# A change to a kernel

A Trainium2 kernel in raw Bass. Each change is traced through the code before it is run; then its result is given, and at the end why.

## The inputs

From the reference program:

~~~python
kernel_name = 'mk_vit_tower_d2_tok_img768_r4_fd49d6'
~~~

The reference program's inputs, by name, type and shape:

~~~text
x: float32 [8, 3, 64, 64]
L0_tok_W0: float32 [64, 48]
L0_tok_b0: float32 [64]
L0_tok_W1: float32 [64, 192]
L0_tok_b1: float32 [64]
L0_tok_W2: float32 [64, 768]
L0_tok_b2: float32 [64]
L0_tok_Wf: float32 [192, 192]
L0_tok_bf: float32 [192]
L0_tok_idx0: int32 [4096]
L0_tok_idx1: int32 [1024]
L0_tok_idx2: int32 [256]
L0_attn_w_in: float32 [576, 192]
L0_attn_w_out: float32 [192, 192]
L0_ffn_router_w: float32 [8, 192]
L0_ffn_w1: float32 [8, 192, 768]
L0_ffn_w2: float32 [8, 768, 192]
L1_attn_W_attn: float32 [192, 576]
L1_attn_b_attn: float32 [576]
L1_attn_P_q: float32 [192, 96]
L1_attn_P_k: float32 [192, 96]
L1_attn_P_v: float32 [192, 96]
L1_attn_W_back: float32 [96, 192]
L1_attn_W_proj: float32 [192, 192]
L1_attn_b_proj: float32 [192]
L1_ffn_Wr: float32 [8, 192]
L1_ffn_W1: float32 [8, 768, 192]
L1_ffn_b1: float32 [8, 768]
L1_ffn_W2: float32 [8, 192, 768]
L1_ffn_b2: float32 [8, 192]
L1_ffn_sW1: float32 [768, 192]
L1_ffn_sb1: float32 [768]
L1_ffn_sW2: float32 [192, 768]
L1_ffn_sb2: float32 [192]
~~~

## The kernel

This version passes the check below. Parts that the changes do not touch are left out, as marked.

~~~python
import concourse.bass as bass
import numpy as np
from concourse import mybir
from contextlib import ExitStack
F32 = mybir.dt.float32
BF16 = mybir.dt.bfloat16
F16 = mybir.dt.float16
I32 = mybir.dt.int32
U32 = mybir.dt.uint32
U8 = mybir.dt.uint8
ALU = mybir.AluOpType
ACT = mybir.ActivationFunctionType
AX = mybir.AxisListType
B, CH, IMG = 8, 3, 64
S, D = 256, 192
T = B * S
P = 128
NT = T // P
DC = D // 2
GP = 16
EMB = 64
H = 12
HD0 = D // H
DK = 96
HD1 = DK // H
E, FF = 8, 768
# ... lines 27 to 34 left out
    def __init__(self, eng, sem, turn=None, each=0):
        self.eng, self.sem, self.n, self.turn, self.each = eng, sem, 0, turn, each
# ... lines 37 to 42 left out
class Core:
    def __init__(self, nc, ctx):
        self.nc, self.ctx, self.sems, self.kept, self.done = nc, ctx, [], [], []
        self.h = self.sb("h", [P, NT, D], F32)
        self.ident = self.sb("ident", [P, P], F32)
# ... lines 48 to 50 left out
        self.scale = self.sb("scale", [P, 6], F32)
# ... lines 52 to 54 left out
    def sb(self, name, shape, dt=F32, ctx=None, side="left"):
        return (ctx or self.ctx).enter_context(self.nc.sbuf_tensor(name, shape, dt, side=side))
    def ps(self, name, shape, dt=F32, ctx=None):
        return (ctx or self.ctx).enter_context(self.nc.psum_tensor(name, shape, dt))
    def sem(self, name):
        self.sems.append(self.nc.alloc_semaphore(name))
        return self.sems[-1]
    def lasting(self, name):
        self.kept.append(self.nc.alloc_semaphore(name))
# ... lines 64 to 71 left out
    def reuse_semaphores(self, last=False):
# ... lines 73 to 77 left out
MATRICES = ("m0_w1", "m0_w2", "m1_w1", "m1_w2", "sh_w1", "sh_w2")
class Weigher:
    def __init__(self, c, a, tag, first, last, ctx, buffers=3, stage=None, places=None, pieces=None, early=0, shared=0):
        self.c, self.a, self.first, self.last = c, a, first, last
# ... lines 82 to 91 left out
        src = self.a[MATRICES[m]][e]
        rows, width = src.shape
        return self.places[self.place[n]][0:rows, 0:width], src, self.c.peaks[0:rows, m, e:e + 1]
    def load(self, sp, first=0, last=None):
# ... lines 96 to 104 left out
        src, _, out = self.piece(n)
        self.wait_staged(act, n)
        act.activation(src, src, ACT.Abs, accum_out=out).then_inc(self.weighed, 1)
    def weigh(self, dve, n):
        src, _, out = self.piece(n)
        self.wait_staged(dve, n)
        self.c.nc.vector.tensor_reduce(out, src, AX.X, ALU.max, apply_absolute_value=True)\
# ... lines 112 to 124 left out
        src, _, out = self.in_turn(i, q)
        dve.wait_ge(self.staged[q], i * 16 + 16)
        self.c.nc.vector.tensor_reduce(out, src, AX.X, ALU.max, apply_absolute_value=True)\
# ... lines 128 to 140 left out
        scale, unscale = self.c.scale[:, m], self.c.unscale[:, m]
# ... lines 142 to 146 left out
class Pieces:
    WIDTH = (2 * FF, FC * D)
    COUNT = 2 * E
# ... lines 150 to 163 left out
        self.high, self.low, self.framed, self.differed, self.lowered = (
            c.lasting(f"m0_{n}") for n in ("high", "low", "framed", "differed", "lowered"))
# ... lines 166 to 177 left out
        before = [m for m in range(n) if self.PLACE[m] == self.PLACE[n]]
# ... lines 179 to 183 left out
        ident = self.c.ident
# ... lines 185 to 188 left out
    def split_high(self, act, n):
        src, hi, lo, scale = self.piece(n)
        act.wait_ge(self.staged[self.PLACE[n]], 16 * self.PLACE[0:n + 1].count(self.PLACE[n]))
        act.activation(hi, src, ACT.Identity, scale=scale).then_inc(self.high, 1)
    def difference(self, pe, n, banks):
        src, hi, lo, scale = self.piece(n)
# ... lines 195 to 205 left out
        src, hi, lo, scale = self.piece(n)
# ... lines 207 to 209 left out
    def split_low(self, dve, n):
        src, hi, lo, scale = self.piece(n)
        dve.wait_ge(self.high, n + 1)
        self.c.nc.vector.scalar_tensor_tensor(lo, src, scale, hi, ALU.mult, ALU.subtract).then_inc(self.low, 1)
# ... lines 214 to 246 left out
def embed(c, a, scratch, out, proj, xnT, vf, views, scale_of, weigher):
    nc = c.nc
    XS = 4096.0
    EACH = 6
# ... lines 251 to 259 left out
        r0 = rest[:, T + pixels:T + pixels + 2 * B * EMB].rearrange("p (a b f) -> p a b f", a=2, b=B)
# ... lines 261 to 291 left out
        ordered, zeroed, cleared = c.sem("tok_ordered"), c.sem("tok_zeroed"), c.sem("tok_cleared")
        turned, kept, summed, shifted, planted, mixed, zkept, hkept, fused, measured = (
            c.sem(n) for n in ("tok_turned", "tok_kept", "tok_summed", "tok_shifted", "tok_planted", "tok_mixed",
                               "tok_zkept", "tok_hkept", "tok_fused", "tok_measured"))
        folded, wkept, sown, bkept, zset, crossed, widened, raised = (
            c.sem(f"tok_{n}") for n in ("folded", "wkept", "sown", "bkept", "zset", "crossed", "widened", "raised"))
        lower, upper = c.sem("tok_lower"), c.sem("tok_upper")
        chain = c.sem("tok_chain")
# ... lines 300 to 524 left out
                def take(i, m0, m1):
                    for m in range(m0, m1):
                        n = i * EACH + m
                        act.wait_ge(multiplied, n + 1)
                        if m < 4:
                            act.activation(qk_of(i, m), po[0:DC, n % 4, :].rearrange("p (b t) -> p b t", b=4), ACT.Copy,
                                           scale=1.0 / XS).then_inc(taken, 1)
                        else:
                            act.activation(v_of(i, m - 4), pair(po[:, n % 4]), ACT.Copy, scale=1.0 / XS)\
                               .then_inc(taken, 1)
# ... lines 535 to 752 left out
def attention0(c, a, scratch, out, proj, pieces, held):
# ... lines 754 to 756 left out
    with ExitStack() as s:
# ... lines 758 to 761 left out
        flat = room[:].rearrange("p b w -> p (b w)").bitcast(BF16)
# ... lines 763 to 771 left out
        with ExitStack() as s1:
# ... lines 773 to 800 left out
            NR, COUNT, LAST = 6, B * H * 2, 8
# ... lines 802 to 810 left out
            with ExitStack() as s2:
# ... lines 812 to 816 left out
                def score(pe, n, k, padded=None):
                    g, img = n % 3, k % B
                    if img < PADDED:
                        if img and padded:
                            pe.wait_ge(padded, 2 * img)
                        for qt in range(2):
                            for j in range(4):
                                r0, t0 = 32 * j, img * S
                                last = nc.tensor.matmul(pp[:, n % 2, j, qt * S:(qt + 1) * S],
                                                        pad[r0:r0 + HD0, g, t0 + qt * P:t0 + (qt + 1) * P],
                                                        pad[r0:r0 + HD0, 3 + g, t0:t0 + S], start=True, stop=True)
                        return last
                    load = k // B * LOADED + img - PADDED
                    if g == 0:
                        pe.wait_ge(loaded_heads[load % 2], 16 * (load // 2 + 1))
                    for j in range(4):
                        h = 4 * g + j
                        for qt in range(2):
                            last = nc.tensor.matmul(pp[:, n % 2, j, qt * S:(qt + 1) * S],
                                                    qkb[:, load % 2, h, qt * P:(qt + 1) * P],
                                                    qkb[:, load % 2, H + h, :], start=True, stop=True)
                    return last
                scored, read, chain, peaked, reduced, xrounded, lifted, padded, rounded, stored = (
                    c.sem(f"a0m_{n}") for n in ("scored", "read", "chain", "peaked", "reduced", "xrounded", "lifted",
                                                "padded", "rounded", "stored"))
                scored_again = c.sem("a0s_scored")
                with nc.Block(no_gpsimd_drain=True) as block:
# ... lines 844 to 872 left out
                    def _(act):
                        def pad_image(img):
                            t0 = img * S
# ... lines 876 to 883 left out
                        def round_image(img):
                            t0 = img * S
# ... lines 886 to 1041 left out
            with ExitStack() as s2:
# ... lines 1043 to 1046 left out
                vnow = c.sb("a0_vnow", [P, 2, 2, D], BF16, s2)
                copied = c.sem("a0c_copied")
                mxc = c.sb("a0_mxc", [P, B], F32, s2)
                pt = c.ps("a0_pt", [P, 3, 2, 2, S], F32, s2)
                pc = c.ps("a0_pc", [P, 2, 512], F32, s2)
                shifted = c.sem("a0c_shifted")
                raised, rounded, mixed = ([c.sem(f"a0c_{n}{j}") for j in range(3)]
                                          for n in ("raised", "rounded", "mixed"))
                taken = (c.sem("a0c_taken0"), c.sem("a0c_taken1"))
# ... lines 1056 to 1059 left out
                with nc.Block(no_gpsimd_drain=True) as block:
# ... lines 1061 to 1066 left out
                    def _(pe):
# ... lines 1068 to 1081 left out
                        def mix(i, n):
                            j, par = n % 3, n // 6
                            pe.wait_ge(rounded[j], i * 4 + n // 3 + 1)
                            if n % 6 == 0:
                                pe.wait_ge(copied, i * 2 + par + 1)
                                pe.wait_ge(taken[par], i)
                            for k in range(2):
                                h = 2 * (n % 6) + k
                                for qt in range(2):
                                    for kt in range(2):
                                        last = nc.tensor.matmul(
                                            pc[:, par, qt * D + h * HD0:qt * D + (h + 1) * HD0],
                                            at[:, j, k, kt, qt * P:(qt + 1) * P],
                                            vnow[:, par, kt, h * HD0:(h + 1) * HD0],
                                            start=(kt == 0), stop=(kt == 1))
                            last.then_inc(mixed[j], 1)
                        def turn(i, ahead):
                            for n in range(12):
                                if n + 3 < ahead:
                                    shift(i, n + 3)
                                mix(i, n)
# ... lines 1103 to 1115 left out
                    def _(act):
                        def turn(i):
                            for n in range(12):
                                j = n % 3
                                act.wait_ge(shifted, i * 12 + n + 1)
                                act.wait_ge(rounded[j], i * 4 + n // 3)
                                act.activation(e[:, j], pt[:, j], ACT.Exp, scale=col["s_s"]).then_inc(raised[j], 1)
# ... lines 1123 to 1126 left out
                    def _(dve):
                        v = nc.vector
                        def take(i, par):
                            for j in range(3):
                                dve.wait_ge(mixed[j], i * 4 + 2 * par + 2)
                            v.tensor_reduce(mxc[:, bass.ds(i * 2 + par, 1)], pc[:, par, 0:2 * D], AX.X, ALU.max,
                                            apply_absolute_value=True).then_inc(measured, 1)
                            v.tensor_copy(ctx0[:, bass.ds(i * 4 + 2 * par, 2), :],
                                          pc[:, par, 0:2 * D].rearrange("p (t d) -> p t d", t=2))\
                             .then_inc(taken[par], 1)
                        def fetch(i, par):
                            v.tensor_copy(vnow[:, par], vi[:, bass.ds(i * 4 + 2 * par, 2), :]).then_inc(copied, 1)
                        def turn(i, first=False, last=False):
                            for n in range(12):
                                j = n % 3
                                dve.wait_ge(raised[j], i * 4 + n // 3 + 1)
                                dve.wait_ge(mixed[j], i * 4 + n // 3)
                                v.tensor_scalar(at[:, j], e[:, j], MAGIC, MAGIC, ALU.add, ALU.subtract)\
                                 .then_inc(rounded[j], 1)
                                if n % 6 == 4:
                                    weigher.weigh_turn(dve, i, n // 6)
                                if n == 2 and not first:
                                    take(i - 1, 1)
                                    fetch(i, 1)
                                if n == 8:
                                    take(i, 0)
                                    if not last:
                                        fetch(i + 1, 0)
# ... lines 1155 to 1169 left out
            with ExitStack() as s2:
# ... lines 1171 to 1185 left out
                pb = c.ps("a0_pb", [P, 2, 1024], BF16, s2)
# ... lines 1187 to 1190 left out
                chain, peaked, reduced, rounded, turned, kept, taken, multiplied, ykept, scaled, lifted, summed, \
                    middled, squared, spread, rooted, inverted, raised, rdone, back, added, measured, warmed = (
# ... lines 1193 to 1197 left out
                with nc.Block(no_gpsimd_drain=True) as block:
# ... lines 1199 to 1208 left out
                    def _(pe):
                        def turn_context(g):
                            pe.wait_ge(rounded, g + 1)
                            if g >= 2:
                                pe.wait_ge(kept, g - 1)
                            for k in range(2):
                                for j in range(4):
                                    last = nc.tensor.transpose(
                                        pb[0:DC, g % 2, (4 * k + j) * P:(4 * k + j + 1) * P],
                                        ci[:, 4 * g + j, k * DC:(k + 1) * DC], c.identb[:])
                            last.then_inc(turned, 1)
# ... lines 1220 to 1389 left out
def experts(c, a, scratch, layer, total_d, prepared=None, following=None, back=None, pieces=None):
# ... lines 1391 to 1393 left out
    BIG, SMALL = 2 * T // (2 * P), E - 1
    MAXT = BIG + SMALL
    COLS = 2 * BIG + SMALL
# ... lines 1397 to 1399 left out
    NV, PARTS = 4, 3
    xn_d = scratch["xn"]
    W = 2 * FF
    with ExitStack() as s:
# ... lines 1404 to 1419 left out
        with ExitStack() as s1:
# ... lines 1421 to 1448 left out
            own = c.sb(f"{L}_own", [P, 2, MAXT], F32, s1)
# ... lines 1450 to 1510 left out
            with nc.Block(no_gpsimd_drain=True) as block:
# ... lines 1512 to 1707 left out
                def _(dve):
# ... lines 1709 to 1773 left out
                    def gates_of():
# ... lines 1775 to 1782 left out
                        flat = gates[:].rearrange("p k t -> p (k t)")
# ... lines 1784 to 1909 left out
        with ExitStack() as s1:
# ... lines 1911 to 1918 left out
            lowered, downed, stored = ((c.sem(f"{L}f_{n}0"), c.sem(f"{L}f_{n}1"))
# ... lines 1920 to 1922 left out
            pq = pu[:, MAXT % 2]
# ... lines 1924 to 2148 left out
class Shared:
# ... lines 2150 to 2171 left out
        self.py = c.ps("sh_py", [P, 2, 512], F32, ctx)
# ... lines 2173 to 2192 left out
    def prepare(self, pool, router):
# ... lines 2194 to 2207 left out
        bias, mine, own, scale = self.bb[:, 0:D], self.bb[:, D:D + 1], self.bb[:, D + 1:D + 2], self.bb[:, D + 2:]
# ... lines 2209 to 2215 left out
    def weights_high(self, act, i):
        src, dst, scale = self.matrices[i]
        act.wait_ge(self.loaded[i], 16)
        act.activation(dst[:, 0, :], src, ACT.Identity, scale=scale).then_inc(self.whigh, 1)
    def weights_low(self, dve, i):
        src, dst, scale = self.matrices[i]
# ... lines 2222 to 2263 left out
    def high(self, act, m):
# ... lines 2265 to 2282 left out
class Halves:
    WIDTH = (2 * FF, FC * D)
    COUNT, FRONT, RAW, PARTS = 2 * E, 7, 4, 3
# ... lines 2286 to 2291 left out
        self.highs, self.scaled, self.lowered = (c.sem(f"hv_{n}") for n in ("highs", "scaled", "lowered"))
# ... lines 2293 to 2303 left out
    def high(self, act, n):
        raw, parts, scale = self.tiles(n)
# ... lines 2306 to 2310 left out
        raw, parts, scale = self.tiles(n)
        act.wait_ge(self.highs, n + 1)
        act.activation(raw, raw, ACT.Identity, scale=scale).then_inc(self.scaled, 1)
    def low(self, pool, n):
        raw, parts, scale = self.tiles(n)
# ... lines 2316 to 2323 left out
class Folded:
    PARTS = 3
# ... lines 2326 to 2340 left out
        self.wscale, self.wunscale, self.vscale, self.sscale = (wsc[:, i:i + 1] for i in range(4))
    COUNT = 16 * 7
# ... lines 2343 to 2353 left out
    def copies(self, part, m):
        rows = DC + m
        src = self.wc1[0:rows, part, m, 0:2 * DK].rearrange("p (h d) -> p h d", h=2 * H)
# ... lines 2357 to 2375 left out
    def high(self, act, pq):
        act.wait_ge(self.folded, 3)
        act.activation(self.wo[0:DK, :], pq[0:DK, 2, 0:D], ACT.Copy).then_inc(self.wfolded, 1)
# ... lines 2379 to 2382 left out
        act.wait_ge(self.cleared, 1)
        for m in range(2):
            act.wait_ge(self.whigh, m + 1)
            act.activation(self.triple(0, m), self.copies(0, m), ACT.Copy).then_inc(self.copied, 1)
        act.wait_ge(self.wfolded, 1)
        act.wait_ge(self.copied, 4)
# ... lines 2389 to 2392 left out
    def low(self, dve, pq):
# ... lines 2394 to 2402 left out
        v.tensor_reduce(self.top[:, 2:3], self.top[:, 0:2], AX.X, ALU.max).then_inc(self.wpeaked, 1)
# ... lines 2404 to 2407 left out
        v.reciprocal(wscale, wunscale).then_inc(self.wscaled, 1)
        dve.wait_ge(self.wscaled, 1)
        v.tensor_scalar(self.vscale, wunscale, 1.0 / 4096.0, None, ALU.mult)
        v.tensor_scalar(self.sscale, wunscale, wunscale, 2.0 ** 20 / float(HD1) ** 0.5, ALU.mult, ALU.mult)
        link(v.tensor_scalar(self.mask[:], self.mask[:], wscale, wscale, ALU.mult, ALU.mult))
        for m in range(2):
            dve.wait_ge(self.whigh, m + 1)
            v.scalar_tensor_tensor(self.wc1[0:DC + m, 1, m, :], pq[0:DC + m, m, 0:3 * DK], wscale[0:DC + m],
                                   self.wc1[0:DC + m, 0, m, :], ALU.mult, ALU.subtract).then_inc(self.wlow, 1)
        dve.wait_ge(self.cleared, 1)
        for m in range(2):
            dve.wait_ge(self.wlow, m + 1)
            v.tensor_copy(self.triple(1, m), self.copies(1, m)).then_inc(self.copied, 1)
        dve.wait_ge(self.copied, 4)
def attention1(c, a, scratch, weights, back):
# ... lines 2423 to 2439 stand in the diff
            with ExitStack() as s2:
                st = c.sb("a1_st", [P, NT, 6], F32, s2)
                mv = c.sb("a1_mv", [P, NT, 2], F32, s2)
                sd = c.sb("a1_sd", [P, NT], F32, s2)
                rs = c.sb("a1_rs", [P, NT], F32, s2)
                xn = c.sb("a1_xn", [P, NT, D], F32, s2)
                xs = c.sb("a1_xs", [DC + 1, 2, 2, T], F16, s2)
                him = c.sb("a1_him", [P, 3, 512], F16, s2)
                pt = c.ps("a1_pt", [P, 4, 512], F32, s2)
                pq = c.ps("a1_pq", [P, 4, 512], F32, s2)
                (cleared, spread, rooted, normed, turned, xhigh, xlow, multiplied, masked, kept, vkept, chain) = (
# ... lines 2451 to 2454 left out
                EACH = 2 * GROUPS + 1
# ... lines 2456 to 2459 left out
                with nc.Block(no_gpsimd_drain=True) as block:
                    @block.sync
                    def _(sp):
                        for n in range(4):
                            halves.fetch(sp, n)
                        weigher.load(sp)
                        for n in range(Halves.FRONT - 1):
                            halves.store(sp, n)
                            halves.fetch(sp, n + 4)
                    @block.gpsimd
                    def _(pool):
# ... lines 2471 to 2478 stand in the diff
                    @block.tensor
                    def _(pe):
                        def turn_rows(g):
                            pe.wait_ge(normed, 2 * g + 2)
                            if g >= 4:
                                pe.wait_ge(xlow, g - 3)
                            for k in range(2):
                                for j in range(2):
                                    last = nc.tensor.transpose(
                                        pt[0:DC, g % 4, k * S + j * P:k * S + (j + 1) * P],
                                        xn[:, 2 * g + j, k * DC:(k + 1) * DC], c.ident[:])
                            last.then_inc(turned, 1)
                        def project(i, z0=0, z1=EACH):
                            pe.wait_ge(xlow, 2 * i + 2)
                            for z in range(z0, z1):
                                n = i * EACH + z
                                if n >= 4:
                                    if is_v(n - 4):
                                        pe.wait_ge(vkept, (n - 4) // EACH + 1)
                                    else:
                                        pe.wait_ge(kept, scores_before(n - 4) + 1)
# ... lines 2500 to 2522 left out
                        pe.wait_ge(cleared, 2)
# ... lines 2524 to 2535 left out
                    def _(act):
# ... lines 2537 to 2540 left out
                        def x_high(g):
                            act.wait_ge(turned, g + 1)
# ... lines 2543 to 2545 left out
                        def take(i, z0=0, z1=EACH):
                            for z in range(z0, z1):
                                n = i * EACH + z
                                act.wait_ge(multiplied, n + 1)
                                if z < 2 * GROUPS:
                                    r, u = z // GROUPS, scores_before(n)
                                    if u >= 3:
                                        act.wait_ge(kept, u - 2)
                                    act.activation(him[:, u % 3, :], pq[:, n % 4, :], ACT.Identity,
                                                   bias=rowc[:, 2 + r:3 + r], scale=rowc[:, r:r + 1])\
                                       .then_inc(masked, 1)
                                    if z % 3 == 2 and 2 * i + z // 3 < Halves.FRONT:
                                        halves.scale(act, 2 * i + z // 3)
# ... lines 2559 to 2567 stand in the diff
                        root(1)
                        take(0, 0, 2)
                        root(2)
                        take(0, 2, 4)
                        root(3)
                        for g in range(2, 4):
                            x_high(g)
                        take(0, 4)
                        for g in range(4, 6):
                            x_high(g)
                        take(1)
# ... lines 2579 to 2582 left out
                        act.wait_ge(vkept, 4)
                    @block.vector
                    def _(dve):
# ... lines 2586 to 2598 left out
                        def norm(q):
                            dve.wait_ge(rooted, q + 1)
                            link(v.reciprocal(rs[:, 4 * q:4 * q + 4], sd[:, 4 * q:4 * q + 4]))
                            for t in range(4 * q, 4 * q + 4):
                                v.tensor_scalar(xn[:, t, :], c.h[:, t, :], mv[:, t, 0:1], rs[:, t:t + 1],
                                                ALU.subtract, ALU.mult).then_inc(normed, 1)
# ... lines 2605 to 2610 left out
                        def take(i, z0=0, z1=2 * GROUPS):
                            for z in range(z0, z1):
                                n = i * EACH + z
                                r, g, u = z // GROUPS, z % GROUPS, scores_before(n)
                                dve.wait_ge(masked, u + 1)
                                v.scalar_tensor_tensor((qs, ks)[r][:, g, i * 512:(i + 1) * 512], pq[:, n % 4, :],
                                                       DOWN, him[:, u % 3, :], ALU.mult, ALU.subtract)\
                                 .then_inc(kept, 1)
# ... lines 2619 to 2644 left out
                        dve.wait_ge(kept, 8 * GROUPS)
            with ExitStack() as s2:
# ... lines 2647 to 2650 left out
                LATE = 5
                SPANS = ((0, LATE), (LATE, B))
                sent = (c.sem("a1r_sent0"), c.sem("a1r_sent1"))
                moved = c.sem("a1r_moved")
                def put_rows(sp, part):
                    t0, t1 = (img * S for img in SPANS[part])
                    sp.dma_start(rows_d[:, t0:t1], rows[:, t0:t1]).then_inc(moved, 16)
                def take_rows(sp, part):
                    t0, t1 = (img * S for img in SPANS[part])
                    sp.wait_ge(moved, 16 * (part + 1))
                    for j in range(4):
                        n = j * PARTS * GROUPS
                        sp.dma_start(qs[32 * j + KS:32 * j + KS + PARTS, :, t0:t1],
                                     rows_d[n:n + PARTS * GROUPS, t0:t1].rearrange("(r g) t -> r g t", r=PARTS))\
                          .then_inc(sent[part], 16)
                def diagonal(bank):
                    return bank.rearrange("p (x c) -> p x c", c=S)[:, :, 0:P]
                def both(major):
# ... lines 2669 to 2677 stand in the diff
                    def bank(part):
                        img0, img1 = SPANS[part]
                        return pa[0:PARTS * H, HOMES[part]].rearrange("r a b -> r (a b)").bitcast(F16)[
                            :, 0:(img1 - img0) * S]
                    with nc.Block(no_gpsimd_drain=True) as block:
                        def split_maxima(eng, g, link, part):
# ... lines 2684 to 2691 left out
                            for r in range(2):
                                link(g.tensor_copy(third(r), top))
                                link(g.tensor_tensor(top, top, third(r), ALU.subtract))
                            g.tensor_copy(third(2), top).then_inc(split, 1)
                        @block.sync
                        def _(sp):
                            for n in range(Halves.FRONT - 1, Halves.COUNT):
                                halves.store(sp, n)
                                halves.fetch(sp, n + 4)
                                if n == Halves.COUNT - 4:
                                    sp.wait_ge(kept, 1)
                                    put_rows(sp, 0)
                                if n == Halves.COUNT - 3:
# ... lines 2705 to 2736 stand in the diff
                        @block.tensor
                        def _(pe):
                            def score(n):
                                j, img, g = n % 2, n // GROUPS, n % GROUPS
                                pe.wait_ge(read[j], n // 2)
                                if n == LAST[0] + 5:
                                    pe.wait_ge(kept, 1)
                                for qt in range(2):
                                    for hh in range(4):
                                        r0, at0 = 32 * hh, img * S
                                        nc.tensor.matmul(pa[:, j, hh, qt * P:(1 + 2 * qt) * P],
                                                         qs[r0:r0 + KS, g, at0 + qt * P:at0 + (qt + 1) * P],
                                                         ks[r0:r0 + KS, g, at0:at0 + P * (qt + 1)],
                                                         start=(qt == 0), stop=False)
                                for hh in range(4):
                                    last = nc.tensor.matmul(diagonal(pa[:, j, hh]), c.identb[:], both(0),
                                                            start=False, stop=True)
                                last.then_inc(scored, 1)
                            def turn_maxima(part):
                                img0, img1 = SPANS[part]
                                pe.wait_ge(split, part + 1)
# ... lines 2758 to 2763 left out
                                last.then_inc(turned, 1)
# ... lines 2765 to 2770 left out
                        def _(dve):
                            v = nc.vector
                            link = Chain(dve, chain).link
                            def maxima(n):
                                j, img, g = n % 2, n // GROUPS, n % GROUPS
                                dve.wait_ge(scored, n + 1)
                                for qt in range(2):
                                    last = v.tensor_reduce(
                                        neg[:, img, qt, 4 * g:4 * g + 4], pa[:, j, :, qt * P:(1 + 2 * qt) * P],
                                        AX.X, ALU.max, negate=True)
                                last.then_inc(read[j], 1)
                            def keep_maxima(part):
                                t0, t1 = (img * S for img in SPANS[part])
                                dve.wait_ge(turned, part + 1)
                                v.tensor_copy(rows[:, t0:t1], bank(part)).then_inc(kept, 1)
                            for n in range(GROUPS * B):
                                maxima(n)
                            dve.wait_ge(split, 1)
                            split_maxima(dve, v, link, 1)
# ... lines 2790 to 2808 stand in the diff
                        put_rows(sp, 1)
# ... lines 2810 to 2823 stand in the diff
                                                     qs[r0:r0 + KS + PARTS, g, at0 + kt * P:at0 + S],
                                                     start=(kt == 0), stop=False)
                            for hh in range(HG):
# ... lines 2827 to 2926 stand in the diff
            py = c.ps("a1_py", [P, 4, 512], F32, s1)
            turned, kept, multiplied, added, oneset, measured = (
                c.sem(f"a1o_{n}") for n in ("turned", "kept", "multiplied", "added", "oneset", "measured"))
            c.retire()
            with nc.Block(no_gpsimd_drain=True) as block:
                @block.tensor
                def _(pe):
                    for g in range(4):
                        for j in range(4):
                            t = 4 * g + j
                            last = nc.tensor.transpose(pt[0:DK, g, j * P:(j + 1) * P],
                                                       cx[:, t].rearrange("p h d -> p (h d)"), c.ident[:])
                        last.then_inc(turned, 1)
                    pe.wait_ge(oneset, 1)
                    for t in range(NT):
                        pe.wait_ge(kept, t // 4 + 1)
# ... lines 2943 to 2947 left out
                def _(act):
                    for g in range(4):
                        act.wait_ge(turned, g + 1)
                        act.activation(cT[0:DK, g * 512:(g + 1) * 512], pt[0:DK, g, :], ACT.Copy).then_inc(kept, 1)
                @block.vector
                def _(dve):
                    nc.vector.memset(cT[DK:DK + 1, :], 1.0).then_inc(oneset, 1)
# ... lines 2955 to 2965 left out
def program(nc, a, out, scratch):
    with ExitStack() as ctx:
        c = Core(nc, ctx)
        split = ExitStack()
# ... lines 2970 to 2982 left out
        c.reuse_semaphores(last=True)
def interpolation(n_in, n_out):
# ... lines 2985 to 2987 left out
    high = np.minimum(low + 1, n_in - 1)
# ... lines 2989 to 3078 left out
~~~

## The check

Each version is built for the chip and then run in the instruction-level simulator with its race detector on. The run must end, and the outputs must be finite and agree with the reference within bounds. A version can fail by a data race, a semaphore race, a deadlock, NaN or inf, wrong values, a read of memory that it has not written, or a refusal by the build. The simulator fills memory that was never written with NaN and refuses most reads of bytes that still belong to an earlier tile. The race detector takes semaphore waits and drains, with what follows from them, as order. Queue order serves between TensorE's matmuls and transposes, except in the row-tile case below; on another engine it does not order a compute instruction's write after an earlier compute instruction's read, whatever the distance. It also counts as data races, when nothing orders them, two engines on one PSUM bank and 32-partition quadrant, reads included; two matmuls from different row tiles of one tiling mode into one bank and quadrant; and two Pool instructions in which different Q7 cores both read or both write the same 16 partitions, the cores being counted from each operand's start partition. A wait on an engine's compute instruction covers its earlier compute instructions. Most reads of SBUF or PSUM bytes last written under another tensor's name are refused, padding included.

## Change 1, to the kernel above

~~~diff
--- before.py
+++ after.py
@@ -2423,17 +2423,23 @@
     nc = c.nc
     PARTS = 3
     KS = PARTS * HD1
-    VW = PARTS * HD1 + 1
+    VW = HD1 + 1
+    COLS = 4 * 32
     XS, DOWN, ROW = 4096.0, 2.0 ** -22, float(2 ** 15)
     PRODUCTS = ((0, 0), (0, 1), (1, 0))
     GROUPS = H // 4
     wo, rowc, mask, wch, wc1 = weights.wo, weights.rowc, weights.mask, weights.wch, weights.wc1
     vscale, sscale = weights.vscale, weights.sscale
     with ExitStack() as s:
-        vv = c.sb("a1_vv", [P, NT, H, HD1], F32, s)
-        vp = c.sb("a1_vp", [P, NT, H, VW], BF16, s)
+        vv = c.sb("a1_vv", [P, NT, GROUPS * (COLS + VW)], F32, s)
         cx = c.sb("a1_cx", [P, NT, H, HD1], F32, s)
         halves = Halves(c, a, scratch, s)
+        def columns_of(t, h):
+            first = h // 4 * COLS + h % 4 * 32
+            return vv[:, t, first:first + 32]
+        def own(t0, t1, d0, d1):
+            return vv[:, t0:t1, :].rearrange("p t (u x) -> p t u x", u=GROUPS)[:, :, :, 0:COLS]\
+                .rearrange("p t u (j x) -> p t u j x", j=4)[:, :, :, :, d0:d1]
         with ExitStack() as s1:
             qs = c.sb("a1_qs", [P, GROUPS, T], F16, s1)
             ks = c.sb("a1_ks", [P, GROUPS, T], F16, s1)
@@ -2471,8 +2477,11 @@
                         pool.memset(xs[DC:DC + 1, 0, 1, :], XS).then_inc(cleared, 1)
                         pool.memset(xs[DC:DC + 1, 1, 1, :], 0.0).then_inc(cleared, 1)
                         pool.wait_ge(cleared, 2)
-                        pool.memset(vp[:, :, :, VW - 1:VW], 1.0).then_inc(cleared, 1)
+                        pool.memset(vv[:], 0.0).then_inc(cleared, 1)
                         pool.wait_ge(cleared, 3)
+                        for u in range(GROUPS):
+                            pool.memset(own(0, NT, HD1, VW)[:, :, u], 1.0).then_inc(cleared, 1)
+                        pool.wait_ge(cleared, 3 + GROUPS)
                         for n in range(Halves.FRONT - 1):
                             halves.low(pool, n)
                         weigher.reduce(pool)
@@ -2559,9 +2568,12 @@
                                     elif z % 3 == 0 and 2 * i + z // 3 < Halves.FRONT:
                                         halves.high(act, 2 * i + z // 3)
                                 else:
-                                    act.activation(vv[:, 4 * i:4 * i + 4],
-                                                   pq[:, n % 4, 0:4 * DK].rearrange("p (t h d) -> p t h d", t=4, h=H),
-                                                   ACT.Identity, scale=vscale).then_inc(vkept, 1)
+                                    act.wait_ge(cleared, 3)
+                                    src = pq[:, n % 4, 0:4 * DK].rearrange("p (t u j d) -> p t u j d", t=4, u=GROUPS, j=4)
+                                    for u in range(GROUPS):
+                                        last = act.activation(own(4 * i, 4 * i + 4, 0, HD1)[:, :, u], src[:, :, u],
+                                                              ACT.Identity, scale=vscale)
+                                    last.then_inc(vkept, 1)
                         root(0)
                         for g in range(2):
                             x_high(g)
@@ -2669,9 +2681,8 @@
                     return mask[:, major:major + 1, :].to_broadcast([P, 2, P])
                 with ExitStack() as s3:
                     pa = c.ps("a1_pa", [P, 2, 4, 512], F32, s3)
-                    scored, chain, split, turned, kept, cast, less, pchain, warm = (
-                        c.sem(f"a1m_{n}") for n in ("scored", "chain", "split", "turned", "kept", "cast", "less",
-                                                    "pchain", "warm"))
+                    scored, chain, split, turned, kept, pchain, warm = (
+                        c.sem(f"a1m_{n}") for n in ("scored", "chain", "split", "turned", "kept", "pchain", "warm"))
                     read = (c.sem("a1m_read0"), c.sem("a1m_read1"))
                     LAST = [GROUPS * img1 - 1 for _, img1 in SPANS]
                     HOMES = (1 - LAST[0] % 2, 0)
@@ -2705,32 +2716,20 @@
                                     take_rows(sp, 0)
                         @block.scalar
                         def _(act):
-                            def cast_v(r):
-                                act.wait_ge(less, r)
-                                act.activation(vp[:, :, :, r * HD1:(r + 1) * HD1], vv[:], ACT.Copy).then_inc(cast, 1)
                             for n in range(Halves.FRONT, Halves.COUNT):
-                                if n - Halves.FRONT < PARTS:
-                                    cast_v(n - Halves.FRONT)
                                 halves.high(act, n)
                                 halves.scale(act, n)
                                 if n == Halves.COUNT - 4:
                                     t0, t1 = (img * S for img in SPANS[0])
                                     act.wait_ge(turned, 1)
                                     act.activation(rows[:, t0:t1], bank(0), ACT.Copy).then_inc(kept, 1)
-                            act.wait_ge(cast, PARTS)
                             act.wait_ge(kept, 2)
                             act.activation(parts[0:1, 0, 0, 0, 0, 0:1], neg[0:1, 0, 0, 0:1], ACT.Exp)\
                                .then_inc(warm, 1)
                             act.wait_ge(warm, 1)
                         @block.gpsimd
                         def _(pool):
-                            def less_v(r):
-                                pool.wait_ge(cast, r + 1)
-                                nc.gpsimd.tensor_tensor(vv[:], vv[:], vp[:, :, :, r * HD1:(r + 1) * HD1], ALU.subtract)\
-                                  .then_inc(less, 1)
                             for n in range(Halves.FRONT - 1, Halves.COUNT):
-                                if 0 < n - Halves.FRONT + 1 < PARTS:
-                                    less_v(n - Halves.FRONT)
                                 if n == Halves.COUNT - 5:
                                     split_maxima(pool, nc.gpsimd, Chain(pool, pchain).link, 0)
                                 halves.low(pool, n)
@@ -2790,19 +2789,15 @@
                             keep_maxima(1)
                             dve.wait_ge(kept, 2)
                 HG = 3
-                LIFT = float(2 ** 15)
+                UNITS = H // HG
                 e = c.sb("a1_e", [P, 4, HG, 3 * P], F32, s2)
-                hl = c.sb("a1_hl", [P, 4, 2, HG, 3 * P], F16, s2)
-                vnow = c.sb("a1_vnow", [P, 2, 2, H, VW], BF16, s2)
-                copied = c.sem("a1c_copied")
-                vsum = c.sb("a1_vsum", [P, 2, 12, HD1], F32, s2)
-                inv = c.sb("a1_inv", [P, 2, 12], F32, s2)
+                flat = c.sb("a1_flat", [P, 2, S], F32, s2)
+                inv = c.sb("a1_inv", [P, 2, 2, 4, GROUPS], F32, s2)
                 pb = c.ps("a1_pb", [P, 2, HG, 512], F32, s2)
-                pc = c.ps("a1_pc", [P, 2, 512], F32, s2)
-                scored, summed, inverted = (c.sem(f"a1c_{n}") for n in ("scored", "summed", "inverted"))
-                raised, taken, high = ((c.sem(f"a1c_{n}0"), c.sem(f"a1c_{n}1")) for n in ("raised", "taken", "high"))
-                mixed, lowered = ([c.sem(f"a1c_{n}{b}") for b in range(4)] for n in ("mixed", "lowered"))
-                turns = B // 2
+                pc = c.ps("a1_pc", [P, 2, 2, S], F32, s2)
+                scored, mixed, copied, turned, inverted, taken = (
+                    c.sem(f"a1c_{n}") for n in ("scored", "mixed", "copied", "turned", "inverted", "taken"))
+                raised = (c.sem("a1c_raised0"), c.sem("a1c_raised1"))
                 with nc.Block(no_gpsimd_drain=True) as block:
                     @block.sync
                     def _(sp):
@@ -2810,14 +2805,15 @@
                         take_rows(sp, 1)
                     @block.tensor
                     def _(pe):
-                        def score(i, n):
-                            j, at0 = n % 2, i * 2 * S + (n // 4) * S
-                            if n % 4 == 0 and 2 * i + n // 4 in (0, LATE):
-                                pe.wait_ge(sent[0 if i == 0 else 1], 16 * 4)
-                            pe.wait_ge(raised[j], i * 4 + n // 2)
+                        def score(n):
+                            j, img = n % 2, n // UNITS
+                            at0 = img * S
+                            if n % UNITS == 0 and img in (0, LATE):
+                                pe.wait_ge(sent[0 if img == 0 else 1], 16 * 4)
+                            pe.wait_ge(raised[j], n // 2)
                             for kt in range(2):
                                 for hh in range(HG):
-                                    h = HG * (n % 4) + hh
+                                    h = HG * (n % UNITS) + hh
                                     r0, g = 32 * (h % 4), h // 4
                                     nc.tensor.matmul(pb[:, j, hh, 2 * kt * P:(2 + kt) * P],
                                                      ks[r0:r0 + KS + PARTS, g, at0 + kt * P:at0 + (kt + 1) * P],
@@ -2827,100 +2823,65 @@
                                 last = nc.tensor.matmul(diagonal(pb[:, j, hh]), c.identb[:], both(1),
                                                         start=False, stop=True)
                             last.then_inc(scored, 1)
-                        def mix(i, n):
-                            pe.wait_ge(lowered[n % 4], i * 2 + n // 4 + 1)
-                            if n % 4 == 0:
-                                pe.wait_ge(copied, i * 2 + n // 4 + 1)
-                            if n % 2 == 0:
-                                pe.wait_ge(taken[n // 2 % 2], i * 2 + n // 4)
-                            for hh in range(HG):
-                                h = HG * (n % 4) + hh
-                                for qt in range(2):
-                                    first = (qt * 6 + h % 6) * VW
-                                    for kt in range(qt + 1):
-                                        blk = qt if kt == 0 else 2
-                                        for r in range(2):
-                                            last = nc.tensor.matmul(
-                                                pc[:, n // 2 % 2, first:first + VW],
-                                                hl[:, n % 4, r, hh, blk * P:(blk + 1) * P],
-                                                vnow[:, n // 4, kt, h, :],
-                                                start=(kt == 0 and r == 0), stop=(kt == qt and r == 1))
-                            last.then_inc(mixed[n % 4], 1)
-                        def turn(i, ahead):
-                            for n in range(8):
-                                if n + 2 < ahead:
-                                    score(i, n + 2)
-                                if n >= 1:
-                                    mix(i, n - 1)
-                                elif i >= 1:
-                                    mix(i - 1, 7)
-                        score(0, 0)
-                        score(0, 1)
-                        for i in range(turns - 1):
-                            turn(i, 10)
-                        turn(turns - 1, 8)
-                        mix(turns - 1, 7)
+                        def mix(n):
+                            img = n // UNITS
+                            pe.wait_ge(raised[n % 2], n // 2 + 1)
+                            if n % UNITS == 0 and img >= 2:
+                                pe.wait_ge(taken, 2 * (img - 1))
+                            for kt in range(2):
+                                for hh in range(HG):
+                                    h = HG * (n % UNITS) + hh
+                                    r0 = 32 * (h % 4)
+                                    last = nc.tensor.matmul(pc[r0:r0 + 32, img % 2, 0, kt * P:S],
+                                                            columns_of(2 * img + kt, h),
+                                                            e[:, n % 4, hh, 2 * kt * P:(2 + kt) * P],
+                                                            start=(kt == 0 and h < 4), stop=(kt == 1 and h >= H - 4))
+                            last.then_inc(mixed, 1)
+                        def turn_context(img):
+                            pe.wait_ge(copied, img + 1)
+                            for t in range(2):
+                                last = nc.tensor.transpose(pc[:, img % 2, 1, t * P:(t + 1) * P],
+                                                           flat[:, img % 2, t * P:(t + 1) * P], c.ident[:])
+                            last.then_inc(turned, 1)
+                        score(0)
+                        score(1)
+                        for n in range(UNITS * B):
+                            if n + 2 < UNITS * B:
+                                score(n + 2)
+                            mix(n)
+                            if n % UNITS == 0 and n > 0:
+                                turn_context(n // UNITS - 1)
+                        turn_context(B - 1)
                     @block.scalar
                     def _(act):
-                        def turn(i):
-                            for n in range(8):
-                                j = n % 2
-                                act.wait_ge(scored, i * 8 + n + 1)
-                                act.wait_ge(lowered[n % 4], i * 2 + n // 4)
-                                act.activation(e[:, n % 4], pb[:, j, :, 0:3 * P], ACT.Exp, scale=sscale).then_inc(raised[j], 1)
-                                if n % 4:
-                                    act.wait_ge(raised[j], i * 4 + n // 2 + 1)
-                                    act.wait_ge(mixed[n % 4], i * 2 + n // 4)
-                                    act.activation(hl[:, n % 4, 0], e[:, n % 4], ACT.Copy, scale=LIFT)\
-                                       .then_inc(high[1], 1)
-                        turn(0)
-                        for i in range(1, turns):
-                            turn(i)
+                        scale = act.alloc_register("a1_scale")
+                        act.reg_load(scale, sscale[0:1, :].bitcast(I32))
+                        for n in range(UNITS * B):
+                            act.wait_ge(scored, n + 1)
+                            if n >= 4:
+                                act.wait_ge(mixed, n - 3)
+                            act.activation(e[:, n % 4], pb[:, n % 2, :, 0:3 * P], ACT.Exp, scale=scale)\
+                               .then_inc(raised[n % 2], 1)
                     @block.vector
                     def _(dve):
                         v = nc.vector
-                        def split_high(i, n):
-                            dve.wait_ge(raised[0], i * 4 + n // 2 + 1)
-                            dve.wait_ge(mixed[n % 4], i * 2 + n // 4)
-                            v.tensor_scalar(hl[:, n % 4, 0], e[:, n % 4], LIFT, None, ALU.mult).then_inc(high[0], 1)
-                        def split_low(i, n):
-                            if n % 4:
-                                dve.wait_ge(high[1], i * 6 + 3 * (n // 4) + n % 4)
-                            else:
-                                dve.wait_ge(high[0], i * 2 + n // 4 + 1)
-                            v.scalar_tensor_tensor(hl[:, n % 4, 1], e[:, n % 4], LIFT, hl[:, n % 4, 0],
-                                                   ALU.mult, ALU.subtract).then_inc(lowered[n % 4], 1)
-                        def take(i, m):
-                            j = m % 2
-                            for b in range(2):
-                                dve.wait_ge(mixed[2 * j + b], i * 2 + m // 2 + 1)
-                            src = pc[:, j, 0:12 * VW].rearrange("p (t d) -> p t d", t=12)
-                            v.tensor_reduce(vsum[:, j],
-                                            src[:, :, 0:VW - 1].rearrange("p t (r d) -> p t d r", r=PARTS),
-                                            AX.X, ALU.add).then_inc(summed, 1)
-                            v.reciprocal(inv[:, j], src[:, :, VW - 1]).then_inc(inverted, 1)
-                            dve.wait_ge(summed, i * 4 + m + 1)
-                            dve.wait_ge(inverted, i * 4 + m + 1)
-                            out = cx[:, bass.ds(i * 4 + 2 * (m // 2), 2), 6 * j:6 * j + 6, :]
-                            v.tensor_tensor(out, vsum[:, j].rearrange("p (t h) d -> p t h d", t=2),
-                                            inv[:, j].rearrange("p (t h) -> p t h", t=2).unsqueeze(3)
-                                            .to_broadcast([P, 2, 6, HD1]), ALU.mult).then_inc(taken[j], 1)
-                        def turn(i):
-                            for img in range(2):
-                                v.tensor_copy(vnow[:, img], vp[:, bass.ds(i * 4 + 2 * img, 2), :, :])\
-                                 .then_inc(copied, 1)
-                            for n in range(8):
-                                if n % 4 == 0:
-                                    split_high(i, n)
-                                split_low(i, n)
-                                if n % 2 == 1 and n > 2:
-                                    take(i, n // 2 - 1)
-                            take(i, 3)
-                        turn(0)
-                        for i in range(1, turns):
-                            turn(i)
-                        dve.wait_ge(taken[0], 2 * turns)
-                        dve.wait_ge(taken[1], 2 * turns)
+                        for img in range(B):
+                            j = img % 2
+                            dve.wait_ge(mixed, UNITS * (img + 1))
+                            v.tensor_copy(flat[:, j, :], pc[:, j, 0, :]).then_inc(copied, 1)
+                            dve.wait_ge(turned, img + 1)
+                            rows_of = pc[:, j, 1, :].rearrange("p (t j x) -> p t j x", t=2, j=4)[:, :, :, 0:GROUPS * VW]\
+                                .rearrange("p t j (u d) -> p t j u d", u=GROUPS)
+                            for t in range(2):
+                                last = v.reciprocal(inv[:, j, t], rows_of[:, t, :, :, HD1])
+                            last.then_inc(inverted, 1)
+                            dve.wait_ge(inverted, img + 1)
+                            for t in range(2):
+                                v.tensor_tensor(cx[:, 2 * img + t].rearrange("p (u j) d -> p j u d", j=4),
+                                                rows_of[:, t, :, :, 0:HD1],
+                                                inv[:, j, t].unsqueeze(3).to_broadcast([P, 4, GROUPS, HD1]),
+                                                ALU.mult).then_inc(taken, 1)
+                        dve.wait_ge(taken, 2 * B)
         with ExitStack() as s1:
             cT = c.sb("a1_cT", [DK + 1, T], F32, s1)
             pt = c.ps("a1_ptt", [P, 4, 512], F32, s1)
~~~

### Trace

1. The hunks, in order.
- Hunk 1: `VW` becomes 9 (`HD1` = 96/12 = 8). `COLS` = 128. `vv` becomes `[P, NT, GROUPS * (COLS + VW)]` = [128, 16, 411] F32. `vp` goes. `columns_of` and `own` are new.
- Hunk 2: Pool memsets all of `vv` to 0, then three memsets of 1.0 through `own`. `cleared` climbs to 6.
- Hunk 3: ScalarE waits on `cleared` 3 and writes V through `own` in three activations. `vkept` is incremented on the last one.
- Hunks 4 and 5: `cast`, `less`, `cast_v` and `less_v` are removed.
- Hunk 6: `hl`, `vnow` and `vsum` go. `flat` is new, `inv` is reshaped, `pc` is [128, 2, 2, 256] F32, and the semaphores are new.
- Hunks 7 and 8: `score(n)` takes a flat index. `mix` and `turn_context` are new. The ScalarE scale comes from a register. The VectorE loop is new.

2. Layout of `vv`. In `own`, a row of 411 splits into u=3 pieces of x=137. Head (u, j) has its values at 137u+32j+0..7 and its 1.0 at 137u+32j+8. `columns_of` starts at 128u+32j. Do the two strides, 137 and 128, disagree?
- u=0: the window holds data at offsets 0..8.
- u=1, j=0: the window is 128..159 and the data lies at 137..145, offsets 9..17.
- u=2, j=3: the window is 352..383 and the data lies at 370..378, offsets 18..26.
- A neighbour does not intrude. Head (1,3) ends at 241, and the window of (2,0) starts at 256. Head (1,0) starts at 137, and the window of (0,3) ends at 127.

Every other column is zero from the memset. Head (u, j) therefore lands in output rows 32j+9u..32j+9u+8, which `rows_of` reads as `(u d)` with d=9. The stagger is intended and consistent.

3. Writers of `vv`. Pool runs `pool.wait_ge(cleared, 3)` between the zeroing and the ones. ScalarE runs `act.wait_ge(cleared, 3)` before its writes. Value 3 can only come from the zeroing, since Pool waits for 2 before issuing it and for 3 before the next increments. The ones (d=8) and the values (d=0..7) are disjoint bytes.

`pe.wait_ge(cleared, 2)` is met by the two `xs` memsets, which Pool itself fences with its wait for 2. The three 1.0 memsets all start at partition 0, so each core keeps its own 16 partitions. The three activations read `pq[:, n % 4]`, and `vkept` on the last one covers the first two. All 411 columns are written under the name `vv`.

4. Removed waits. `act.wait_ge(less, r)`, `act.wait_ge(cast, PARTS)` and `pool.wait_ge(cast, r + 1)` guarded only `vp` and the subtractions into `vv`. Both are gone. ScalarE still ends on `kept` 2 and `warm` 1.

5. PSUM space. `pb` is 2×3×512×4 B = 6 banks. `pc` is 2×2×256×4 B = 4096 B, 2 banks, one per `img % 2`. Columns 0..255 hold the mix and 256..511 hold the transpose. The total is 8, the outer shape having the same byte size as before.

6. `score` and Exp.
- `score(n)` waits `raised[j] >= n // 2`. For n=2 that is Exp 0, and for n=31 it is `raised[1]` 15, Exp 29. The slot `pb[:, j]` is free.
- The last value of `h` is 3·3+2 = 11. `sent[1]` is awaited at n=20, img 5.
- Exp n waits on `scored` n+1. For n≥4 it also waits on `mixed` n−3, which means `mix(n-4)` has finished reading `e[:, n % 4]`.
- `mix(n)` waits `raised[n % 2] >= n // 2 + 1`, which is Exp n.
- On TensorE, `mix(n-4)` is issued before `score(n)` ends its dependence chain, so no cycle forms.

7. Accumulation in `mix`. `start` holds for kt=0 and h<4.
- Unit 0 (h=0,1,2) starts quadrants 0, 1 and 2 over columns 0..255, then kt=1 adds on columns 128..255.
- Unit 1 (h=3,4,5): h=3 starts quadrant 3, while h=4 and h=5 add into quadrants 0 and 1.
- The Trainium skill, "PSUM — Partial Sum Buffer", states that a starting matmul clears bits only in the quadrants it writes. The start at h=3 therefore leaves quadrants 0..2 accumulating.
- The moving operand has columns 0..255 for kt=0 and 256..383 for kt=1. The widths 256 and 128 match the outputs.
- All these matmuls contract over partitions 0..127, a single row tile, and both operands are F32.
- `stop` falls on h=8 (unit 2) and h=9..11 (unit 3), the last write of each quadrant.

8. TensorE against VectorE on `pc`, image by image.
- Image 0: VectorE waits for `mixed` 4, copies bank 0 into `flat` and raises `copied` to 1.
- `turn_context(0)` is issued after `mix(4)`, which writes bank 1. It waits for `copied` 1 and writes bank 0.
- VectorE waits for `turned` 1 and reads bank 0. `taken` reaches 2.
- `mix(8)` for image 2 waits `taken >= 2`, so bank 0 is free. For image 7, `mix(28)` waits for 12, which covers images 0..5.
- The transposes set bits only on columns 256..511 after the mix has finished, and the starts of the next image on that bank clear them.
- Is there a cycle? `taken` 2 needs `turned` 1, which is issued before `mix(5)`. The final `turn_context(7)` needs `copied` 8, which needs `mixed` 32. Both are reachable.

9. VectorE's own buffers.
- Does the copy of image 2 overwrite `flat[:, 0]` under `turn_context(0)`? VectorE passed `turned` 1 earlier, which orders it.
- `inv[:, 0]` is rewritten at image 2 after the reads by image 0's multiplies. VectorE waits for `mixed` 12, which follows `mix(8)`, which waited for `taken` 2. The write is ordered through TensorE.
- The read after write on `inv` is closed by `dve.wait_ge(inverted, img + 1)`.
- Each `tensor_tensor` has one PSUM input and three free dimensions [4, 3, 8]. The index h = 4u+j matches `(u j)`.
- The denominators at d=8 are sums of the exponentials. Each row's maximum is subtracted, so they are nonzero.

10. The register scale. `act.reg_load(scale, sscale[0:1, :].bitcast(I32))` reads partition 0 of `sscale`. That value is written by VectorE in `Folded.low`, blocks earlier. It derives from `top[:, 2:3]`, and the cross-partition reduction that would make it uniform is left out. Bass makes a register a value through `snap()`, while here the raw register is passed as `scale=scale`. The Trainium skill, "ScalarE: Activation LUTs", names the scale as an immediate or a per-partition pointer. On a register as scale the Trainium skill does not say. The printed lines do not decide whether the builder accepts it.

11. Precision. The F16 high and low split of `e` and the three-part BF16 split of V are replaced by direct F32 operands. No narrowing is added on this path.

12. Weighing. The layout, the accumulation flags, the bank hand-overs and the semaphore counts all close on printed lines. No fault certain on every schedule was found. The one open point is the register passed as the activation scale, where a refusal by the build is possible. The riskiest new access is the restart of bank `pc[:, img % 2]` by `mix` while VectorE may still read the transposed half. It is closed by `pe.wait_ge(taken, 2 * (img - 1))`. The version is expected to pass.

Verdict before the run: it passes the check (chance of passing: 62 in 100).

### Result

The version passed the check. It also gave the right result on a Trainium2 chip.

## Why change 1 passed

A near version failed with a data race:

~~~text
PsumBankConflict: PSUM bank conflict (core 0): PE WRITE(a1_pc) and the earlier DVE READ(a1_pc) both use PSUM bank 6, partitions 0-31, and nothing orders them: the earlier instruction is DVE instruction #928 and engine PE is only synchronized with DVE instructions through #924.
Prior Instruction I-9442 : DVE TensorTensor out=[dt.float32@a1_cx_set+96:[[1536, 128], [8, 4], [32, 3], [1, 8]]] in=[dt.float32@a1_pc_set+384:[[1024, 128], [32, 4], [9, 3], [1, 8]], dt.float32@a1_inv_set+12:[[48, 128], [1, 12], [0, 8]]] op=AluOpType.mult  update:S[a1c_taken]++1
[cut]
~~~

From that version to this one:

~~~diff
--- before.py
+++ after.py
@@ -2828,5 +2828,5 @@
                             pe.wait_ge(raised[n % 2], n // 2 + 1)
                             if n % UNITS == 0 and img >= 2:
-                                pe.wait_ge(copied, img - 1)
+                                pe.wait_ge(taken, 2 * (img - 1))
                             for kt in range(2):
                                 for hh in range(HG):
@@ -2840,6 +2840,4 @@
                         def turn_context(img):
                             pe.wait_ge(copied, img + 1)
-                            if img >= 2:
-                                pe.wait_ge(taken, 2 * (img - 1))
                             for t in range(2):
                                 last = nc.tensor.transpose(pc[:, img % 2, 1, t * P:(t + 1) * P],
~~~

The tightest place is the PSUM tile `pc` of shape `[P, 2, 2, S]` in F32. Each `pc[:, img % 2]` is 2×256×4 = 2048 bytes, one bank, holding both the mix half and the transposed half. Image `img` restarts the bank that VectorE read for image `img - 2`.

The rule comes from the check, from the message, and from the Trainium skill, "PSUM — Partial Sum Buffer": two engines on one bank and quadrant collide even on disjoint columns.

The near version's only wait on VectorE in `mix` was `pe.wait_ge(copied, img - 1)`. For image 2 that is `copied` 1, the copy out of half 0. The reciprocals and both multiplies reading half 1 come later on VectorE, and the `taken` wait stood in `turn_context`, issued after those matmuls.

The message fits. I-9442 is the `tensor_tensor` reading `a1_pc` at offset 384 = 256 + 128, which is j=0, half 1, t=1, in bank 6. VectorE was known only through #924, likely the copy, four instructions before #928. The PE write on partitions 0-31 is likely `mix(8)` with h=0.

The passing line `pe.wait_ge(taken, 2 * (img - 1))` in `mix` waits for 2 at image 2, covering both multiplies. The later `turn_context` transposes come after `mix` passed that wait. The near version on a chip: not run.

The trace in hindsight. The forecast was right. Step 8 decided it: `mix(8)` waits for `taken` 2, `mix(28)` for 12, and step 12 named that same wait as closing the riskiest access, the one the near version broke.

Step 10 rested on left-out lines for whether `sscale` is uniform across partitions, and left the raw register in `scale=scale` open. The build accepted it and the chip gave the right result, which settles both for these inputs. Step 2 took `GROUPS` = 3 and `HD1` = 8 from printed constants. The order of the 1.0 memsets before `mix` rests on `pool.wait_ge(cleared, 3 + GROUPS)` and the block boundaries, which step 3 did not spell out.

To carry over. When a change packs a matmul output and a transpose output into the two halves of one PSUM bank, check that the first TensorE write of the next round waits for the last VectorE read of either half, not only of the half it overwrites.
